# Transformer block: self-attention, cross-attention and feed-forward over 32 batches

A Trainium2 kernel in raw Bass, and a series of changes to it. Each change is traced through the code, then its result is given.

The kernel runs a self-attention pass and a cross-attention pass as 64 pipelined batches, then a feed-forward pass, on five engine streams ordered by semaphores. In each iteration `t` the tensor engine issues four steps: scores for the current batch and the rest of its query-key and value units, value-weighted sums and output projections for earlier batches, and the first query-key units of the next batch. All but the scores share the four 2 KiB banks of `unit_ps`; `BANK_OF` assigns the banks, and `bank_free` makes a new writer wait for the reader of the bank's former content. The Scalar engine evacuates the high part of each query-key and attended result and the Vector engine subtracts it to obtain the remainder, so that scores and output projections use three float32r terms. The Pool engine normalises probabilities and splits weights, and DMAs move rows, weights and transposed blocks.

## The inputs

The reference program's inputs, by name, type and shape:

~~~text
x: float32 [32, 256, 256]
ctx_768: float32 [32, 256, 192]
L0_xattn_ln1_g: float32 [256]
L0_xattn_ln1_b: float32 [256]
L0_xattn_ln2_g: float32 [256]
L0_xattn_ln2_b: float32 [256]
L0_xattn_ln3_g: float32 [256]
L0_xattn_ln3_b: float32 [256]
L0_xattn_sa_wq: float32 [256, 1024]
L0_xattn_sa_wk: float32 [256, 1024]
L0_xattn_sa_wv: float32 [256, 1024]
L0_xattn_sa_wo: float32 [1024, 256]
L0_xattn_sa_bo: float32 [256]
L0_xattn_ca_wq: float32 [256, 1024]
L0_xattn_ca_wk: float32 [192, 1024]
L0_xattn_ca_wv: float32 [192, 1024]
L0_xattn_ca_wo: float32 [1024, 256]
L0_xattn_ca_bo: float32 [256]
L0_xattn_ff_w1: float32 [256, 2048]
L0_xattn_ff_b1: float32 [2048]
L0_xattn_ff_w2: float32 [1024, 256]
L0_xattn_ff_b2: float32 [256]
~~~

## The kernel

This version passes the check below. Parts that the changes do not touch are left out, as marked.

~~~python
from contextlib import ExitStack
from concourse import mybir
F32 = mybir.dt.float32
F32R = mybir.dt.float32r
ALU = mybir.AluOpType
ACT = mybir.ActivationFunctionType
AX_X = mybir.AxisListType.X
P = 128
D = 256
DK = D // P
S = 256
IT = S // P
H = 16
DH = 64
DA = H * DH
PAIRS = H // 2
HALF = PAIRS // 2
BEGUN = 4
WHOLE = 3
FF_WHOLE = 2
STARTING, TURNING = 6, 4
LOADING, FF_LOADING = 12, 12
LOADS_FROM, FF_LOADS_FROM = 3, 3
WARM, WARM_AGAIN = 28, 14
STEPS = PAIRS // 2
SHIFTED_W1, SHIFTED_W2, SHIFTED_ROWS = 32, 80, 16
RING = 4
BLK = 32
NB = P // BLK
ROWS = 2 * IT
BANKS = 4
MOVES = 16 * NB
STAGES = 3
EPS = 1e-5
SCALE = DH ** -0.5
DFF = 4 * D
FT = DFF // P
WCOLS = 2048
QUARTER = WCOLS // 4
FILL, START, SECOND = ("nxt",), ("cur", "nxt"), ("prv", "cur", "nxt")
STEADY, LAST, DRAIN = ("old", "prv", "cur", "nxt"), ("old", "prv", "cur"), ("old", "prv")
LEFT, RIGHT = slice(0, DH), slice(DH, 2 * DH)
STEP_UNITS = (
    ((("qk", 3), "cur"), (("qk", 4), "cur"), (("qk", 5), "cur"), (("wo", 1), "old")),
    ((("a", 0), "prv"), (("a", 1), "prv"), (("a", 2), "prv"), (("a", 3), "prv")),
    ((("qk", 6), "cur"), (("qk", 7), "cur"), (("v", 0, 0), "cur"), (("v", 0, 1), "cur"), (("v", 1, 0), "cur"),
     (("v", 1, 1), "cur"), (("x",), "nxt")),
    ((("qk", 0), "nxt"), (("qk", 1), "nxt"), (("qk", 2), "nxt"), (("wo", 0), "prv")),
)
ORDER = [user for step in STEP_UNITS for user in step]
BANK_OF = {("qk", 3): 3, ("qk", 4): 2, ("qk", 5): 1, ("wo", 1): 0,
           ("a", 0): 3, ("a", 1): 0, ("a", 2): 1, ("a", 3): 2,
           ("qk", 6): 0, ("qk", 7): 3, ("v", 0, 0): 1, ("v", 0, 1): 2, ("v", 1, 0): 0, ("v", 1, 1): 1, ("x",): 3,
           ("qk", 0): 3, ("qk", 1): 2, ("qk", 2): 0, ("wo", 0): 1}
assert set(BANK_OF) == {u for u, _ in ORDER} and len(STEP_UNITS) == STEPS
LAST_ATTENDED = (3, 2, 0, 3)
TURNED, DOWN = 2, (1, 3)
def bank_of(unit):
    return BANK_OF[unit]
def by_tensor(b):
    return isinstance(b, int) and b < WHOLE
def user_before(t, unit, batches):
    place = [u for u, _ in ORDER].index(unit)
    while not isinstance(t, int) or t >= -1:
        place -= 1
        if place < 0:
# ... lines 67 to 77 left out
def units_of(t, n, parts):
    units = [(u, part) for u, part in STEP_UNITS[n] if part in parts and (u != ("x",) or by_tensor(t + 1))]
    early = [(("v", 0, 0), "cur")]
    if parts == FILL:
        return [user for user in units if user[0] != ("qk", 2)]
    if parts == START:
        return [(("qk", 2), "cur")] + units if n == 0 else early if n == 1 else [user for user in units if user not in early]
    return units
def two_steps_before(b, n):
    return (b, n - 2) if n >= 2 else (b - 1, n + 2)
def batch_of(t, part):
    return {"old": t - 2, "prv": t - 1, "cur": t, "nxt": t + 1}[part]
def at_least(eng, sem, value):
    if not (isinstance(value, int) and value <= 0):
        eng.wait_ge(sem, value)
# ... lines 93 to 101 left out
PIECES = (("qk", 0), ("qk", 2), ("qk", 4), ("v", 0), ("qk", 6), ("v", 1), ("wo", 0), ("wo", 1))
QUERIES = (0, 1, 2, 4)
OUTPUT = (6, 7)
# ... lines 105 to 116 left out
def block_kernel(nc, x, ctx, ln1_g, ln1_b, ln2_g, ln2_b, ln3_g, ln3_b, sa_wq, sa_wk, sa_wv, sa_wo, sa_bo,
                 ca_wq, ca_wk, ca_wv, ca_wo, ca_bo, ff_w1, ff_b1, ff_w2, ff_b2, out):
    B = x.shape[0]
    DC = ca_wk.shape[0]
    stack = ExitStack()
    with stack:
        def sb(name, shape, dt=F32):
            return stack.enter_context(nc.sbuf_tensor(name, shape, dt))
        def psum(name, shape):
            return stack.enter_context(nc.psum_tensor(name, shape, F32))
        def sem(name):
            return stack.enter_context(nc.semaphore(name))
        x_sa = nc.dram_tensor("x_sa_dram", (B, S, D), F32).ap()
        x_ca = nc.dram_tensor("x_ca_dram", (B, S, D), F32).ap()
        rows_t = nc.dram_tensor("rows_t_dram", (DK, P, S), F32).ap()
# ... lines 132 to 153 left out
        neg_mean = sb("neg_mean", [P, IT])
        ln_shift = sb("ln_shift", [P, IT])
        zero = sb("zero", [P, IT])
        hT = sb("hT", [P, DK, S])
        hT_hi = sb("hT_hi", [P, 2, DK, S], F32R)
        hT_lo = sb("hT_lo", [P, 2, DK, S], F32R)
        qk = sb("qk", [P, 4 * RING * S + SHIFTED_W2 + 48], F32R)
        qk_hi = qk[:, 0:2 * RING * S].rearrange("p (r a s) -> p r a s", r=RING, a=2)
        qk_lo = qk[:, 2 * RING * S:4 * RING * S].rearrange("p (r a s) -> p r a s", r=RING, a=2)
        v_f = sb("v_f", [P, IT, H, DH])
        probs = sb("probs", [P, 2, ROWS, S])
        neg_max = sb("neg_max", [P, RING, 2 * IT])
        row_sum = sb("row_sum", [P, RING, 2 * IT])
        row_inv = sb("row_inv", [P, RING, 2 * IT])
        blocks = sb("blocks", [P, 2, NB, 2, IT * ROWS * BLK])
        pT = sb("pT", [P, STEPS, NB, 2, IT * ROWS * BLK])
# ... lines 170 to 190 left out
        PARAMS = 16 * 8
# ... lines 192 to 227 left out
        class Attention(NormSemaphores):
            def __init__(self, name):
# ... lines 230 to 249 left out
                self.wo_done = sem(f"{name}_wo_done")
            def bank_free(self, eng, t, unit):
                user = user_before(t, unit, 2 * B)
                if user:
                    (kind, *rest), b = user
                    if kind == "qk":
                        at_least(eng, self.qk_lo, b * PAIRS + rest[0] + 1)
                    elif kind == "v":
                        at_least(eng, self.v_done, b * 4 + 2 * rest[0] + rest[1] + 1)
                    elif kind == "wo":
                        at_least(eng, self.wo_done, b * 2 + rest[0] + 1)
                    elif kind == "a":
                        at_least(eng, self.a_lo_done, b * STEPS + rest[0] + 1)
                    else:
                        at_least(eng, self.h_done, b + 1)
# ... lines 265 to 280 left out
        TOTAL = 2 * B
        def pass_of(b, home):
            return home if not isinstance(b, int) else sa if b < B else ca
        def over_attention(eng, iteration, starting=STARTING, turning=TURNING):
            iteration(-1, FILL, sa)
            iteration(0, START, sa)
            iteration(1, SECOND, sa)
            for t in range(2, starting + 1):
                iteration(t, STEADY, sa)
            with eng.Fori(starting + 1, B - 2, 1) as t:
                iteration(t, STEADY, sa)
            for t in range(B - 2, B + 2 + turning):
                iteration(t, STEADY, sa if t < B else ca)
            with eng.Fori(B + 2 + turning, TOTAL - 2, 1) as t:
                iteration(t, STEADY, ca)
            iteration(TOTAL - 2, STEADY, ca)
            iteration(TOTAL - 1, LAST, ca)
            iteration(TOTAL, DRAIN, ca)
# ... lines 299 to 301 left out
        def attended_bank(b, n):
            return unit_ps[:, LAST_ATTENDED[n] if isinstance(b, int) and b == TOTAL - 1 else bank_of(("a", n)), :]
# ... lines 304 to 310 left out
        def hi_first(t, n):
            return placed(t, n, {(-1, 3): [1], (0, 0): [3], (0, 1): [5]}, {})
# ... lines 313 to 316 left out
        def lo_vector(t, n):
            return {(-1, 2): [0], (-1, 3): [1], (0, 0): [2], (0, 1): [4]}.get((t, n), []) if isinstance(t, int) else []
# ... lines 319 to 322 left out
        def piece_done(eng, ph, piece):
            i = PIECES.index(piece)
            eng.wait_ge(w_lo_done[i], (1 if ph is sa else 2) * len(columns(piece)[0]))
        def by_blocks(t, parts):
            return parts in (STEADY,) and "nxt" in parts
        def rows_ahead(t, parts):
            return parts in (START, STEADY) and not (isinstance(t, int) and t + 2 >= B)
# ... lines 330 to 339 left out
        def blocks_next(t, parts):
            return "nxt" in parts and not by_tensor(t + 1)
        def shuffled(rows):
            return rows.rearrange("p (k c j) -> p k j c", c=BLK, j=NB)
        def straight(rows):
            return rows.rearrange("p (k j c) -> p k j c", c=BLK, j=NB)
        def tiles(a):
            return a.rearrange("(i p) d -> p i d", p=P)
        def f32(a):
            return a.bitcast(F32)
# ... lines 350 to 354 left out
        def _(sp):
# ... lines 356 to 367 left out
            def wait_remainders(times):
                for i, piece in enumerate(PIECES):
                    sp.wait_ge(w_lo_done[i], times * len(columns(piece)[0]))
            def load_cross_weight(slot, quarter):
                w = ca.weights[slot]
# ... lines 373 to 376 left out
                if w.shape[0] == DC and k:
                    sp.dma_start(w_stage[LEFT, slot, cols], w[P:, part]).then_inc(ca_ld, 16)
                    sp.dma_start(w_stage[RIGHT, slot, cols], w[P:, part]).then_inc(ca_ld, 16)
                else:
                    sp.dma_start(w_stage[:, slot, cols], w[k * P:(k + 1) * P, part]).then_inc(ca_ld, 16)
            def load_ff_weight(k, quarter):
                w, cols = ff_weights[k], slice(quarter * QUARTER, (quarter + 1) * QUARTER)
                if (k, quarter) == (0, 0):
                    wait_remainders(2)
                if len(w.shape) == 3:
                    rows = w.shape[1] // 4
                    sp.dma_start(w_stage[:, k, cols].rearrange("p (k n) -> p k n", k=rows),
                                 w[:, quarter * rows:(quarter + 1) * rows, :]).then_inc(ff_ld[k], 16)
                else:
                    sp.dma_start(w_stage[:, k, cols], w[:, cols]).then_inc(ff_ld[k], 16)
            def in_register(value):
                return value if isinstance(value, int) else sp.to_reg(value)
            def load_rows(b, rows):
                normalised, stored = in_register(b), in_register(16 * (b + B + 1))
                sp.wait_ge(ff.ln_done, normalised)
                sp.wait_ge(at.stored, stored)
                sp.dma_start(x_ln[:], rows).then_inc(ff.x_ld, 16)
            def store_row_blocks(sems, b, whole):
                sp.wait_ge(sems.row_blocks, b - whole + 1)
# ... lines 401 to 488 left out
        def _(pe):
            def three(a_hi, a_lo, b_hi, b_lo):
                return [(a_hi, b_hi), (a_hi, b_lo), (a_lo, b_hi)]
            def product(dst, terms, start=True, stop=True):
                for n, (a, b) in enumerate(terms):
                    last = nc.tensor.matmul(dst, a, b, start=start and n == 0, stop=stop and n == len(terms) - 1)
                return last
            def scores(t, m):
                g = t * PAIRS + m
                r = m % RING
                pe.wait_ge(at.qk_lo, g + 1)
                at_least(pe, at.exp_done, g - 1)
                for it in range(IT):
                    rows = slice(it * P, (it + 1) * P)
                    for n, (q, k) in enumerate(((qk_hi, qk_hi), (qk_hi, qk_lo), (qk_lo, qk_hi))):
                        for hd, part in enumerate((LEFT, RIGHT)):
                            last = nc.tensor.matmul(s_ps[:, m % 2, hd, it * S:(it + 1) * S], q[part, r, 0, rows],
                                                    k[part, r, 1, :], start=n == 0, stop=n == 2)
                last.then_inc(at.s_full, 1)
            def attend(b, n, home):
                o = attended_bank(b, n)
                pe.wait_ge(*landed(b, n, home))
                pe.wait_ge(at.v_done, 4 * b + (2 if n < STEPS // 2 else 4))
                for i in range(2):
                    p = pT[:, n, :, i, :].rearrange("p a (j h i c) -> p j h i a c", j=IT, h=2, i=IT)
                    for jt in range(IT):
                        for hd, part in enumerate((LEFT, RIGHT)):
                            last = nc.tensor.matmul(o[part, i * S:(i + 1) * S], v_f[:, jt, 2 * (2 * n + i) + hd, :],
                                                    p[:, jt, hd], start=jt == 0, stop=jt == IT - 1)
                last.then_inc(at.o_full, 1)
            def projection(slot, cols, side, tokens):
# ... lines 520 to 526 left out
                return terms
            def project_out(b, half, it, home):
                ph = pass_of(b, home)
                bank = unit_ps[:, bank_of(("wo", half)), :]
                if it == 0:
                    if isinstance(b, int) and b == ph.first:
                        piece_done(pe, ph, ("wo", half))
                    pe.wait_ge(at.a_lo_done, b * STEPS + 2 * half + 2)
                rows = slice(it * P, (it + 1) * P)
                last = product(bank[:, it * D:(it + 1) * D],
                               [term for m in range(half * HALF, (half + 1) * HALF)
                                for term in three(a_hi[:, m, rows], a_lo[:, m, rows], w_hi[:, 3, m * D:(m + 1) * D],
                                                  w_lo[:, 3, m * D:(m + 1) * D])])
                if it == IT - 1:
                    last.then_inc(at.wo_full, 1)
            def queries(b, m, home):
                ph = pass_of(b, home)
                if m == 0:
                    pe.wait_ge(at.x_lo, b + 1)
                if isinstance(b, int) and b == ph.first and m % 2 == 0:
                    piece_done(pe, ph, ("qk", m))
                product(unit_ps[:, bank_of(("qk", m)), 0:S], projection(0, slice(m * P, (m + 1) * P), 0, slice(0, S)))
            def keys(b, m, home):
                ph = pass_of(b, home)
                if m == 0 and ph.has_ctx:
                    pe.wait_ge(at.ctx_lo, 2 * (b - ph.first + 1))
                product(unit_ps[:, bank_of(("qk", m)), S:2 * S],
                        projection(1, slice(m * P, (m + 1) * P), ph.kv, slice(0, S))).then_inc(at.qk_full, 1)
            def run_unit(t, home, unit, part):
                b = batch_of(t, part)
                ph = pass_of(b, home)
                first = isinstance(b, int) and b == ph.first
                bank = unit_ps[:, bank_of(unit), :]
                at.bank_free(pe, t if (unit, part) in ORDER else t - 1, unit)
                if unit[0] == "qk":
                    queries(b, unit[1], home)
                    keys(b, unit[1], home)
                elif unit[0] == "v":
                    _, c, jt = unit
                    if first and jt == 0:
                        piece_done(pe, ph, ("v", c))
                    rows = slice(jt * P, (jt + 1) * P)
                    cols = slice(c * HALF * P, (c + 1) * HALF * P)
                    product(bank, [(h, w) for w, h in projection(2, cols, ph.kv, rows)]).then_inc(at.v_full, 1)
                elif unit[0] == "wo":
                    for it in range(IT):
                        project_out(b, unit[1], it, home)
                elif unit[0] == "a":
                    attend(b, unit[1], home)
                else:
                    pe.wait_ge(at.ln_done, b + 1)
                    for k in range(DK):
                        for it in range(IT):
                            last = nc.tensor.transpose(bank[:, k * S + it * P:k * S + (it + 1) * P],
                                                       x_n[:, it, k * P:(k + 1) * P], ident[:])
                    last.then_inc(at.x_full, 1)
# ... lines 583 to 592 left out
                                                                              ff_rows_lo[:, parity, k, :])])
                last.then_inc(ff.p_full, 1)
            def down(b, m):
                pe.wait_ge(ff.u_lo, b * FT + m + 1)
                if m == 0:
                    at_least(pe, ff.y_done, IT * b)
                for it, bank in enumerate(unit_ps[:, i, :] for i in DOWN):
                    rows = slice(it * P, (it + 1) * P)
                    last = product(bank[:, 0:D], three(hid_hi[:, m, rows], hid_lo[:, m, rows],
                                                       ff_w2_hi[:, m * D:(m + 1) * D], ff_w2_lo[:, m * D:(m + 1) * D]),
                                   start=m == 0, stop=m == FT - 1)
                    if m == FT - 1:
                        last.then_inc(ff.w2_full, 1)
            def transpose_rows(b, bank):
                pe.wait_ge(ff.ln_done, b + 1)
                for k in range(DK):
                    for it in range(IT):
                        last = nc.tensor.transpose(bank[:, k * S + it * P:k * S + (it + 1) * P],
                                                   x_n[:, it, k * P:(k + 1) * P], ident[:])
                last.then_inc(ff.x_full, 1)
            def end_attention():
# ... lines 614 to 622 left out
                for it in range(IT):
                    project_out(last, 1, it, ca)
            def begin_end(t):
                at.bank_free(pe, t + 1, ("wo", 1))
                for it in range(IT):
                    project_out(t - 1, 1, it, ca)
                pe.wait_ge(at.exp_done, TOTAL * PAIRS)
                transpose_rows(0, s_ps[:, 1, 1, :])
                pe.wait_ge(at.v_done, 4 * t + 4)
                attend(t, 0, ca)
                attend(t, 1, ca)
                pe.wait_ge(at.wo_done, 2 * t)
                attend(t, 2, ca)
            def attention_iteration(t, parts, home):
                if parts == DRAIN:
                    end_attention()
                    return
                for n in range(STEPS):
                    if "cur" in parts:
                        scores(t, 2 * n)
                        scores(t, 2 * n + 1)
                    units = units_of(t, n, parts)
                    if n == 3 and "prv" in parts and "nxt" in parts:
                        if by_tensor(t + 1):
                            run_unit(t, home, ("wo", 0), "prv")
                        for m in range(3):
                            at.bank_free(pe, t, ("qk", m))
                            queries(t + 1, m, home)
                        for m in range(3):
                            keys(t + 1, m, home)
                        if not by_tensor(t + 1):
                            run_unit(t, home, ("wo", 0), "prv")
                    else:
                        for unit, part in units:
                            run_unit(t, home, unit, part)
                    if n == 2 and parts == FILL:
                        keep_busy(WARM_AGAIN)
                    if n == 3 and parts == LAST:
                        begin_end(t)
            def keep_busy(times):
                for _ in range(times):
                    nc.tensor.transpose(unit_ps[:, 1, 0:P], ident[:], ident[:])
            pe.wait_ge(const_ready, 4)
            keep_busy(WARM)
            over_attention(pe, attention_iteration)
            def iteration(t, parts, parity):
                for m in range(FT):
                    if "cur" in parts and not (parts == START and m < BEGUN):
                        hidden(t, m, parity)
                    if m == BEGUN + 1 and parts == START:
                        pe.wait_ge(at.wo_done, 2 * TOTAL)
                        transpose_rows(1, unit_ps[:, TURNED, :])
# ... lines 675 to 684 left out
        def _(act):
            def split_piece(p):
                i = p % len(PIECES)
                act.wait_ge(piece_ld[i], 16 * (2 if p >= len(PIECES) and i in OUTPUT else len(columns(PIECES[i])[0])))
                if p >= len(PIECES):
                    act.wait_ge(ca_ld, 16 * 16)
# ... lines 691 to 704 left out
            def load_rows(sems, ph, b):
# ... lines 706 to 712 left out
                whole = sems is ff or by_tensor(b)
                act.dma_start(x_ln[:], tiles(rows) if whole else rows.rearrange("(p i) d -> p i d", i=IT)).then_inc(sems.x_ld, 16)
            def normalise(sems, b):
                act.wait_ge(sems.x_ld, 16 * (b + 1))
# ... lines 717 to 728 left out
            def scale_rows(b, home):
                g = pass_of(b, home).norm
                act.wait_ge(at.rows_ld, 16 * (b - WHOLE + 1))
                if isinstance(b, int) and b == ca.first:
                    act.wait_ge(rows_scaled, 2)
                act.wait_ge(at.x_lo, b)
                for k in range(DK):
                    op = nc.scalar.activation(hT[:, k, :].rearrange("p (q r i) -> p q i r", q=NB, i=IT),
                                              rows_in[:, k, :].rearrange("p (q i r) -> p q i r", q=NB, i=IT),
                                              ACT.Identity, bias=ln_bias[:, g, k:k + 1], scale=ln_gain[:, g, k:k + 1])
                op.then_inc(at.h_done, 1)
# ... lines 740 to 749 left out
            def attended_hi(b, n):
                act.wait_ge(at.o_full, b * STEPS + n + 1)
                if n % 2 == 0:
                    at_least(act, at.wo_full, 2 * b - 2 + n // 2 + 1)
                nc.scalar.copy(a_hi[:, 2 * n:2 * n + 2, :],
                               attended_bank(b, n).rearrange("p (i s) -> p i s", i=2)).then_inc(at.a_hi_done, 1)
            def split_rows(b, free):
                if free:
                    at_least(act, at.qk_full, b * PAIRS)
                else:
                    at_least(act, at.v_full, 4 * b)
                act.wait_ge(at.h_done, b + 1)
                nc.scalar.copy(hT_hi[:, 0, :, :], hT[:]).then_inc(at.x_hi, 1)
            def split_context(b):
                at_least(act, at.v_full, 4 * b)
                act.wait_ge(at.ctx_ld, 16 * (b - ca.first + 1))
                at_least(act, at.ctx_lo, 2 * (b - ca.first))
                nc.scalar.copy(hT_hi[:, 1, :, :], ctx_in[:]).then_inc(at.ctx_hi, 1)
            def split_unit(t, unit, part):
                b = batch_of(t, part)
                bank = unit_ps[:, bank_of(unit), :]
                if unit[0] == "qk":
                    act.wait_ge(at.qk_full, b * PAIRS + unit[1] + 1)
                    nc.scalar.copy(qk_hi[:, unit[1] % RING, :, :],
                                   bank.rearrange("p (a s) -> p a s", a=2)).then_inc(at.qk_hi, 1)
                elif unit[0] == "v":
                    _, c, jt = unit
                    act.wait_ge(at.v_full, 4 * b + 2 * c + jt + 1)
                    at_least(act, at.o_full, b * STEPS - 2 + 2 * c)
                    nc.scalar.copy(v_f[:, jt, c * PAIRS:(c + 1) * PAIRS, :],
                                   bank.rearrange("p (h d) -> p h d", d=DH)).then_inc(at.v_done, 1)
            def gelu(t, m):
                g = t * FT + m
# ... lines 783 to 786 left out
            def hidden_hi(t, m):
                act.wait_ge(ff.hid_done, t * FT + m + 1)
                nc.scalar.copy(hid_hi[:, m, :], hid[:, m % 2, :]).then_inc(ff.u_hi, 1)
            def rows_hi(b, side):
                act.wait_ge(ff.h_done, b + 1)
                nc.scalar.copy(ff_rows_hi[:, side, :, :], hT[:]).then_inc(ff.x_hi, 1)
            def end_attention():
                last = TOTAL - 1
# ... lines 795 to 803 left out
            def attention_iteration(t, parts, home):
# ... lines 805 to 812 left out
                def apply_norms(n):
                    for sems, _, b, _, m in norms(t, parts, home):
                        if n == m:
                            if sems is ff:
                                act.wait_ge(at.row_blocks, TOTAL - WHOLE)
                            normalise(sems, b)
                for n in range(STEPS):
                    evacuated = [user for user in units_of(t, n, parts) if user[0][0] in ("qk", "v")]
                    early = evacuated[:{0: 2 if parts == START else 1, 1: 1, 2: 1, 3: 2}[n]]
                    late = evacuated[len(early):]
                    if late and late[0][0] == ("qk", 7) and late[1][0] == ("v", 0, 0):
                        late[:2] = late[1::-1]
                    if n == 2 and parts == STEADY:
                        apply_norms(1)
                    if n == 3 and parts == FILL:
                        split_rows(t + 1, False)
                    for p in hi_first(t, n):
                        split_piece(p)
# ... lines 831 to 835 left out
                    if n == 1 and "prv" in parts:
                        attended_hi(t - 1, 0)
                    for user in early:
                        split_unit(t, *user)
                    if "cur" in parts:
                        exponentials(t, 2 * n + 1)
                    if n == 1 and "prv" in parts:
                        for k in range(1, STEPS):
                            attended_hi(t - 1, k)
                    for user in late:
                        if user[0] == ("v", 1, 1) and "nxt" in parts and not in_context:
                            split_rows(t + 1, False)
                        if user[0] == ("v", 1, 0 if in_context else 1) and to_context:
                            split_context(t + 1)
                        split_unit(t, *user)
                        if user[0] == ("qk", 5) and blocks_next(t, parts):
                            scale_rows(t + 1, home)
                        if user[0] == ("qk", 7) and in_context and "nxt" in parts:
                            split_rows(t + 1, True)
                    if parts not in (SECOND, STEADY):
                        apply_norms(n)
                    if n == 2 and parts == SECOND:
# ... lines 858 to 883 left out
        def _(dve):
            def split_queries(p):
                dve.wait_ge(w_hi_done, p + 1)
                nc.vector.scalar_tensor_tensor(columns_of(w_lo, PIECES[p], 0), columns_of(w_stage, PIECES[p], 0), SCALE,
                                               f32(columns_of(w_hi, PIECES[p], 0)), ALU.mult,
                                               ALU.subtract).then_inc(w_lo_done[p], 1)
            def split_ff_weight(k):
                dve.wait_ge(ff_hi_done, k + 1)
                nc.vector.tensor_tensor(ff_w1_lo[:, k, :], w_stage[:, k, :], f32(w_hi[:, k, :]), ALU.subtract).then_inc(ff_lo_done, 1)
            def norm_statistics(ph, b):
                dve.wait_ge(ph.x_ld, 16 * (b + 1))
# ... lines 895 to 901 left out
            def normalise(ph, b):
                whole = isinstance(b, int) and b < FF_WHOLE
                dve.wait_ge(ph.stats_done, b + 1)
                dve.wait_ge(ph.rstd_ready, b + 1)
                for it in range(IT):
                    op = nc.vector.tensor_scalar(shuffled(x_n[:, it, :]) if whole else x_n[:, it, :],
                                                 straight(x_ln[:, it, :]) if whole else x_ln[:, it, :],
                                                 mean_var[:, it, 0:1], rstd[:, it:it + 1], ALU.subtract, ALU.mult)
                op.then_inc(ph.ln_done, 1)
            def transpose_rows(sems, b):
                dve.wait_ge(sems.ln_done, b + 1)
                nc.vector.transpose(row_blocks[:].rearrange("p e (i r) -> p i e r", i=IT),
                                    x_n[:].rearrange("p i (e c) -> p i e c", c=BLK)).then_inc(sems.row_blocks, 1)
# ... lines 915 to 917 left out
            def maxima(t, m):
                dve.wait_ge(at.s_full, t * PAIRS + m + 1)
                nc.vector.tensor_reduce(neg_max[:, m % RING, :], s_ps[:, m % 2, :, :].rearrange("p h (i j) -> p (h i) j", j=S),
                                        AX_X, ALU.max, negate=True).then_inc(at.max_done, 1)
            def invert_sums(t, m):
                dve.wait_ge(at.exp_done, t * PAIRS + m + 1)
                nc.vector.reciprocal(row_inv[:, m % RING, :], row_sum[:, m % RING, :]).then_inc(at.inv_done, 1)
            def transpose_blocks(t, m, home):
                n = m // 2
# ... lines 927 to 933 left out
            def attended_lo(b, n):
                dve.wait_ge(at.a_hi_done, b * STEPS + n + 1)
                nc.vector.tensor_tensor(a_lo[:, 2 * n:2 * n + 2, :], attended_bank(b, n).rearrange("p (i s) -> p i s", i=2),
                                        f32(a_hi[:, 2 * n:2 * n + 2, :]), ALU.subtract).then_inc(at.a_lo_done, 1)
            def qk_remainders(b, m):
                dve.wait_ge(at.qk_hi, b * PAIRS + m + 1)
                nc.vector.tensor_tensor(qk_lo[:, m % RING, :, :],
                                        unit_ps[:, bank_of(("qk", m)), :].rearrange("p (a s) -> p a s", a=2),
                                        f32(qk_hi[:, m % RING, :, :]), ALU.subtract).then_inc(at.qk_lo, 1)
            def scale_inputs(b, home):
                dve.wait_ge(at.x_full, b + 1)
                at_least(dve, at.x_lo, b)
                for k in range(DK):
                    op = scale_shift(pass_of(b, home), k, unit_ps[:, bank_of(("x",)), k * S:(k + 1) * S])
                op.then_inc(at.h_done, 1)
            def x_remainder(b):
                dve.wait_ge(at.x_hi, b + 1)
                nc.vector.tensor_tensor(hT_lo[:, 0, :, :], hT[:], f32(hT_hi[:, 0, :, :]), ALU.subtract).then_inc(at.x_lo, 1)
            def context_remainder(b):
                dve.wait_ge(at.ctx_hi, b - ca.first + 1)
                nc.vector.tensor_tensor(hT_lo[:, 1, 0, :], ctx_in[:, 0, :], f32(hT_hi[:, 1, 0, :]), ALU.subtract).then_inc(at.ctx_lo, 1)
            def project_out(b, half):
                dve.wait_ge(at.wo_full, 2 * b + half + 1)
                if half == 0:
                    dve.wait_ge(at.xrb_done, b + 1)
                    at_least(dve, at.stored, 16 * b)
                else:
                    dve.wait_ge(at.wo_done, 2 * b + 1)
                other = x_out if half else x_rb
                nc.vector.tensor_tensor(x_out[:], unit_ps[:, bank_of(("wo", half)), :].rearrange("p (i d) -> p i d", d=D),
                                        other[:], ALU.add).then_inc(at.wo_done, 1)
# ... lines 965 to 970 left out
            def scale_rows(b):
                dve.wait_ge(ff.rows_ld, 16 * (b - 1))
                for k in range(DK):
                    op = nc.vector.tensor_scalar(hT[:, k, :].rearrange("p (q r i) -> p q i r", q=NB, i=IT),
                                                 rows_in[:, k, :].rearrange("p (q i r) -> p q i r", q=NB, i=IT),
                                                 ln_gain[:, 2, k:k + 1], ln_bias[:, 2, k:k + 1], ALU.mult, ALU.add)
                op.then_inc(ff.h_done, 1)
            def rows_lo(b, side):
                dve.wait_ge(ff.x_hi, b + 1)
                nc.vector.tensor_tensor(ff_rows_lo[:, side, :, :], hT[:], f32(ff_rows_hi[:, side, :, :]), ALU.subtract).then_inc(ff.x_lo, 1)
            def scale_transposed(b, bank):
                dve.wait_ge(ff.x_full, b + 1)
                for k in range(DK):
                    op = scale_shift(ff, k, bank[:, k * S:(k + 1) * S])
                op.then_inc(ff.h_done, 1)
            def scale_context_norm():
                dve.wait_ge(param_ld, PARAMS)
                for a in (ln_gain, ln_bias):
                    nc.vector.tensor_scalar(a[:, ca.norm, :], a[:, ca.norm, :], SCALE, None, ALU.mult).then_inc(rows_scaled, 1)
            def end_attention():
                last = TOTAL - 1
# ... lines 992 to 1009 left out
            def attention_iteration(t, parts, home):
                if parts == DRAIN:
                    end_attention()
                    return
                in_context = parts != FILL and pass_of(t, home).has_ctx
                to_context = "nxt" in parts and pass_of(t + 1, home).has_ctx
                for n in range(STEPS):
                    pairs = [(batch_of(t, part), unit[1]) for unit, part in units_of(t, n, parts) if unit[0] == "qk"]
                    if n == 3 and "nxt" in parts and not in_context:
                        x_remainder(t + 1)
                    if "cur" in parts:
                        maxima(t, 2 * n)
                    if n == 0 and "prv" in parts:
                        qk_remainders(t, 2)
                    if n == 3 and to_context:
                        context_remainder(t + 1)
                    if n and "cur" in parts:
                        transpose_blocks(t, 2 * n - 1, home)
                    elif n == 0 and "prv" in parts:
                        transpose_blocks(t - 1, PAIRS - 1, home)
                    if "cur" in parts:
                        maxima(t, 2 * n + 1)
                    if parts != FILL:
                        for p in lo_vector(t, n):
                            split_queries(p)
                    if "cur" in parts:
                        invert_sums(t, 2 * n)
                    if n == 3 and parts == LAST:
                        split_ff_weight(0)
                    if n == 2 and "prv" in parts:
                        attended_lo(t - 1, 3)
                    for pair in pairs[:{0: 2 if parts == START else 1, 1: 0, 2: 1, 3: 2}[n]]:
                        qk_remainders(*pair)
                    for sems, ph, b, s, _ in norms(t, parts, home):
                        if n == s:
# ... lines 1045 to 1060 left out
                    if n == 1 and "cur" in parts:
                        transpose_blocks(t, 2 * n, home)
                    for pair in pairs[{0: 2 if parts == START else 1, 1: 0, 2: 1, 3: 3}[n]:]:
                        qk_remainders(*pair)
                    if n == 0 and "old" in parts:
                        project_out(t - 2, 1)
                    if n == 3 and "prv" in parts:
                        project_out(t - 1, 0)
                    if n == 2 and "nxt" in parts and in_context:
                        x_remainder(t + 1)
                    if n == 2 and "nxt" in parts and by_tensor(t + 1):
                        if parts == FILL:
                            dve.wait_ge(norm_ld, 16 * 2)
                        scale_inputs(t + 1, home)
                    if n == 2 and blocks_ahead(t, parts):
                        transpose_rows(at, t + 2)
                    if n == 2 and isinstance(t, int) and t == 2:
                        scale_context_norm()
                    if parts == FILL:
                        for p in lo_vector(t, n):
                            split_queries(p)
                    if n == 3 and parts == LAST:
                        project_out(t - 1, 1)
            over_attention(dve, attention_iteration)
            def iteration(t, parts, parity):
                for m in range(FT):
# ... lines 1087 to 1092 left out
                    if m == 0 and by_blocks(t, parts):
                        dve.wait_ge(ff.x_full, 2)
                        normalise(ff, t + 1)
                        transpose_rows(ff, t + 1)
                    if m == 1 and "prv" in parts:
                        dve.wait_ge(ff.xrb_done, t)
                        for it, bank in enumerate(unit_ps[:, b, :] for b in DOWN):
                            dve.wait_ge(ff.w2_full, IT * (t - 1) + it + 1)
                            nc.vector.tensor_tensor(x_out[:, it, :], bank[:, 0:D], x_rb[:, it, :], ALU.add).then_inc(ff.y_done, 1)
                    if m == BEGUN + 1 and parts == START:
                        scale_transposed(1, unit_ps[:, TURNED, :])
                    if m == FT - 4 and by_blocks(t, parts):
                        scale_rows(t + 1)
# ... lines 1106 to 1113 left out
        def _(pool):
            nc.gpsimd.memset(neg_half[:], -0.5).then_inc(const_ready, 1)
            nc.gpsimd.memset(eps[:], EPS).then_inc(const_ready, 1)
            nc.gpsimd.memset(zero[:], 0.0).then_inc(const_ready, 1)
            nc.gpsimd.memset(ident[:], 0.0).then_inc(ident_zero, 1)
            pool.wait_ge(ident_zero, 1)
            nc.gpsimd.affine_select(out=ident[:], in_=ident[:], compare_op=ALU.not_equal, fill=1.0, base=0,
                                    pattern=[[-1, P]], channel_multiplier=1).then_inc(const_ready, 1)
            pool.wait_ge(const_ready, 4)
            def deviation(ph, b):
                pool.wait_ge(ph.stats_done, b + 1)
                nc.gpsimd.tensor_tensor(var_eps[:], mean_var[:, :, 1], eps[:], ALU.add).then_inc(ph.eps_done, 1)
                nc.gpsimd.tensor_tensor(neg_mean[:], zero[:], mean_var[:, :, 0], ALU.subtract).then_inc(ph.eps_done, 1)
                pool.wait_ge(ph.eps_done, 3 * b + 2)
                nc.gpsimd.tensor_tensor(rstd[:], var_eps[:], neg_half[:], ALU.pow).then_inc(ph.eps_done, 1)
# ... lines 1129 to 1136 left out
            def split_piece(p):
                i = p % len(PIECES)
                pool.wait_ge(w_hi_done, p + 1)
                for slot in columns(PIECES[i])[0]:
                    if p >= len(PIECES) or slot > 0:
                        nc.gpsimd.tensor_tensor(columns_of(w_lo, PIECES[i], slot), columns_of(w_stage, PIECES[i], slot % STAGES),
                                                f32(columns_of(w_hi, PIECES[i], slot)), ALU.subtract).then_inc(w_lo_done[i], 1)
            def normalise(t, m):
                pool.wait_ge(at.inv_done, t * PAIRS + m + 1)
                nc.gpsimd.tensor_tensor(probs[:, m % 2, :, :], probs[:, m % 2, :, :],
                                        row_inv[:, m % RING, :].unsqueeze(2).broadcast_to([P, ROWS, S]),
                                        ALU.mult).then_inc(at.norm_done, 1)
            def context_remainders(b):
# ... lines 1150 to 1152 left out
                nc.gpsimd.tensor_tensor(hT_hi[RIGHT, 1, 1, :], ctx_in[RIGHT, 1, :], f32(hT_hi[RIGHT, 1, 1, :]),
                                        ALU.subtract).then_inc(at.ctx_lo, 1)
                pool.wait_ge(at.ctx_lo, 2 * c + 2)
            def hidden_lo(t, m):
                pool.wait_ge(ff.u_hi, t * FT + m + 1)
                nc.gpsimd.tensor_tensor(hid_lo[:, m, :], hid[:, m % 2, :], f32(hid_hi[:, m, :]), ALU.subtract).then_inc(ff.u_lo, 1)
            def end_attention():
                pool.wait_ge(ff_hi_done, 2)
                nc.gpsimd.tensor_tensor(ff_w1_lo[:, 1, :], w_stage[:, 1, :], f32(w_hi[:, 1, :]), ALU.subtract).then_inc(ff_lo_done, 1)
                residual(at, TOTAL - 1, ca.norm)
                pool.wait_ge(ff_hi_done, 3)
                nc.gpsimd.tensor_tensor(ff_w2_lo, w_stage[:, 2, :], f32(ff_w2_hi), ALU.subtract).then_inc(ff_w2_split, 1)
            def attention_iteration(t, parts, home):
                if parts == DRAIN:
# ... lines 1167 to 1198 left out
_INS = ["x", "ctx_768"] + ["L0_xattn_" + n for n in (
    "ln1_g ln1_b ln2_g ln2_b ln3_g ln3_b sa_wq sa_wk sa_wv sa_wo sa_bo ca_wq ca_wk ca_wv ca_wo ca_bo "
    "ff_w1 ff_b1 ff_w2 ff_b2").split()]
_BY_BLOCK = "ln1_g ln1_b ln2_g ln2_b ln3_g ln3_b sa_wq sa_wk sa_wv ca_wq ff_w1".split()
def kernel(**inputs):
# ... lines 1204 to 1209 left out
    for name in _INS:
# ... lines 1211 to 1218 left out
        args.append(nc.dram_tensor(f"in_{name}_dram", a.shape, _mybir.dt.from_np(a.dtype), kind="ExternalInput").ap())
    shape = arrays["in_x_dram"].shape
    args.append(nc.dram_tensor("out_dram", shape, F32, kind="ExternalOutput").ap())
# ... lines 1222 to 1225 left out
~~~

## The check

Each version is built for the chip and then run in the instruction-level simulator with its race detector on. The run must end, and the outputs must be finite and agree with the reference within bounds. A version can fail by a data race (a PSUM bank conflict among them), a semaphore race, a deadlock, NaN or inf, wrong values, a read of memory that it has not written, or a refusal by the build. The simulator fills memory that was never written with NaN and refuses most reads of bytes that still belong to an earlier tile.

## Change 1, to the kernel above

~~~diff
--- before.py
+++ after.py
@@ -23,6 +23,7 @@
 LOADS_FROM, FF_LOADS_FROM = 3, 3
 WARM, WARM_AGAIN = 28, 14
 STEPS = PAIRS // 2
+K_BEHIND_Q, QK_APART, QK_RING = 368, 640, 2688
 SHIFTED_W1, SHIFTED_W2, SHIFTED_ROWS = 32, 80, 16
 RING = 4
 BLK = 32
@@ -157,9 +158,9 @@
         hT = sb("hT", [P, DK, S])
         hT_hi = sb("hT_hi", [P, 2, DK, S], F32R)
         hT_lo = sb("hT_lo", [P, 2, DK, S], F32R)
-        qk = sb("qk", [P, 4 * RING * S + SHIFTED_W2 + 48], F32R)
-        qk_hi = qk[:, 0:2 * RING * S].rearrange("p (r a s) -> p r a s", r=RING, a=2)
-        qk_lo = qk[:, 2 * RING * S:4 * RING * S].rearrange("p (r a s) -> p r a s", r=RING, a=2)
+        qk = sb("qk", [P, 2 * QK_RING], F32R)
+        qk_hi, qk_lo = ([qk[:, o + r * QK_APART:o + r * QK_APART + 2 * K_BEHIND_Q].rearrange("p (a s) -> p a s", a=2)[:, :, 0:S]
+                         for r in range(RING)] for o in (0, QK_RING))
         v_f = sb("v_f", [P, IT, H, DH])
         probs = sb("probs", [P, 2, ROWS, S])
         neg_max = sb("neg_max", [P, RING, 2 * IT])
@@ -502,8 +503,8 @@
                     rows = slice(it * P, (it + 1) * P)
                     for n, (q, k) in enumerate(((qk_hi, qk_hi), (qk_hi, qk_lo), (qk_lo, qk_hi))):
                         for hd, part in enumerate((LEFT, RIGHT)):
-                            last = nc.tensor.matmul(s_ps[:, m % 2, hd, it * S:(it + 1) * S], q[part, r, 0, rows],
-                                                    k[part, r, 1, :], start=n == 0, stop=n == 2)
+                            last = nc.tensor.matmul(s_ps[:, m % 2, hd, it * S:(it + 1) * S], q[r][part, 0, rows],
+                                                    k[r][part, 1, :], start=n == 0, stop=n == 2)
                 last.then_inc(at.s_full, 1)
             def attend(b, n, home):
                 o = attended_bank(b, n)
@@ -770,7 +771,7 @@
                 bank = unit_ps[:, bank_of(unit), :]
                 if unit[0] == "qk":
                     act.wait_ge(at.qk_full, b * PAIRS + unit[1] + 1)
-                    nc.scalar.copy(qk_hi[:, unit[1] % RING, :, :],
+                    nc.scalar.copy(qk_hi[unit[1] % RING],
                                    bank.rearrange("p (a s) -> p a s", a=2)).then_inc(at.qk_hi, 1)
                 elif unit[0] == "v":
                     _, c, jt = unit
@@ -937,9 +938,9 @@
                                         f32(a_hi[:, 2 * n:2 * n + 2, :]), ALU.subtract).then_inc(at.a_lo_done, 1)
             def qk_remainders(b, m):
                 dve.wait_ge(at.qk_hi, b * PAIRS + m + 1)
-                nc.vector.tensor_tensor(qk_lo[:, m % RING, :, :],
+                nc.vector.tensor_tensor(qk_lo[m % RING],
                                         unit_ps[:, bank_of(("qk", m)), :].rearrange("p (a s) -> p a s", a=2),
-                                        f32(qk_hi[:, m % RING, :, :]), ALU.subtract).then_inc(at.qk_lo, 1)
+                                        f32(qk_hi[m % RING]), ALU.subtract).then_inc(at.qk_lo, 1)
             def scale_inputs(b, home):
                 dve.wait_ge(at.x_full, b + 1)
                 at_least(dve, at.x_lo, b)
@@ -1019,8 +1020,6 @@
                         x_remainder(t + 1)
                     if "cur" in parts:
                         maxima(t, 2 * n)
-                    if n == 0 and "prv" in parts:
-                        qk_remainders(t, 2)
                     if n == 3 and to_context:
                         context_remainder(t + 1)
                     if n and "cur" in parts:
@@ -1032,6 +1031,8 @@
                     if parts != FILL:
                         for p in lo_vector(t, n):
                             split_queries(p)
+                    if n == 0 and "prv" in parts:
+                        qk_remainders(t, 2)
                     if "cur" in parts:
                         invert_sums(t, 2 * n)
                     if n == 3 and parts == LAST:
~~~

The change replaces the dense `qk` tile with padded slots, given as lists of views in `qk_hi` and `qk_lo`, and issues `qk_remainders(t, 2)` later in step 0. Two things are to be checked: whether the query and key columns of all `RING` slots stay disjoint inside `qk`, and whether nothing the Vector engine waits for before that call depends on the `qk_lo` count it posts.

Slot `r` of `qk_hi` starts at column 640r. Its 736 columns are cut into two parts of 368, and `[:, :, 0:S]` keeps 256 of each: queries at 640r to 640r+255, keys at 640r+368 to 640r+623. The raw slice reaches 96 columns into the next slot, but those are dropped. Slot 3 slices up to 2656, below 2688, and `qk_lo` ends at 5344 in a tile of 5376. No two slots share a column.

In step 0 `maxima(t, 0)`, `transpose_blocks(t - 1, PAIRS - 1, home)` and `maxima(t, 1)` now come first. The maxima wait for `s_full` of 8t+1 and 8t+2. `scores(t, 1)` needs `qk_lo` 8t+2, posted by `pairs[:2]` in step 3 of the iteration before, and `exp_done` 8t, which belongs to batch t-1, as does the transposed pair. `lo_vector` is empty for t of 1 and above.

The call posts 8t+3. `scores(t, 2)` awaits that in step 1, and `("wo", 1)` awaits it for bank 0; both are issued behind `scores(t, 1)`. Pair 3 still follows, so the counts keep their order and no circle closes.

Verdict: it passes the check.

Result: the version passed the check.

## Change 2, on top of change 1

~~~diff
--- before.py
+++ after.py
@@ -662,7 +662,7 @@
                         begin_end(t)
             def keep_busy(times):
                 for _ in range(times):
-                    nc.tensor.transpose(unit_ps[:, 1, 0:P], ident[:], ident[:])
+                    nc.tensor.transpose(unit_ps[:, 3, 0:P], ident[:], ident[:])
             pe.wait_ge(const_ready, 4)
             keep_busy(WARM)
             over_attention(pe, attention_iteration)
@@ -1020,6 +1020,8 @@
                         x_remainder(t + 1)
                     if "cur" in parts:
                         maxima(t, 2 * n)
+                    if n == 0 and "prv" in parts:
+                        qk_remainders(t, 2)
                     if n == 3 and to_context:
                         context_remainder(t + 1)
                     if n and "cur" in parts:
@@ -1031,8 +1033,6 @@
                     if parts != FILL:
                         for p in lo_vector(t, n):
                             split_queries(p)
-                    if n == 0 and "prv" in parts:
-                        qk_remainders(t, 2)
                     if "cur" in parts:
                         invert_sums(t, 2 * n)
                     if n == 3 and parts == LAST:
~~~

The change points the warm-up transposes of `keep_busy` at bank 3 of `unit_ps` and puts `qk_remainders(t, 2)` back right after the first `maxima` of step 0. Two things are to be checked: whether the `qk_hi` count awaited there is reachable before `maxima(t, 1)`, and whether bank 3 holds no value still to be read whenever `keep_busy` writes it.

`qk_remainders(t, 2)` waits for `qk_hi` of 8t+3. The Scalar engine posts it in step 3 of iteration t-1, where `early` takes pairs 0 and 1 and `late` holds pair 2. That copy waits for `qk_full` 8t+3, which `keys(t, 2)` posts before the tensor engine issues `scores(t, 0)`. Neither step needs a maximum of batch t, so the count is reachable.

In the `FILL` iteration, step 2 runs the unit `("x",)` for batch 0. `BANK_OF` places it in bank 3: four transposes fill columns 0 to 511, and the last one posts `x_full` 1. Directly behind it `keep_busy(WARM_AGAIN)` issues 14 transposes of `ident` into `unit_ps[:, 3, 0:P]`, with no wait in between.

The Vector engine's `scale_inputs(0)` waits for `x_full` 1 only and then reads bank 3. That count covers the 28 warm-up transposes and the four of `x_n`, not the 14 behind them. Read and writes of one bank are unordered, which is a data race, and the identity also lands on columns 0 to 127 of the transposed input.

Verdict: it fails with a data race.

Result: the version failed with a data race.

~~~text
PsumBankConflict: PSUM bank conflict (core 0): DVE READ(unit_ps) and the earlier PE WRITE(unit_ps) both use PSUM bank 7, partitions 0-31, and nothing orders them: the earlier instruction is PE instruction #46 and engine DVE is only synchronized with PE instructions through #32. Two engines may not access one 2048-byte PSUM bank within the same 32-partition quadrant at the same time, reads included and whether or not their bytes overlap (here partitions 0-127 on PE and 0-127 on DVE): the bank is one single-ported RAM per partition and the hardware does not arbitrate. On trn2 the NEFF runs to completion and NRT reports TRAINIUM_NC_ERROR_TYPE_PSUM_COLLISION (NRT_EXEC_COMPLETED_WITH_ERR, code 1004), a colliding read can return corrupted data and a colliding Activation or DVE write is mostly dropped; measured for every pairing of a PE write, an Activation read or write and a DVE read or write in one block, clean across quadrants and across banks. Order the two with a semaphore wait, or put them on different banks. (neuron-cc's scheduler fences such pairs, in a pass concourse does not run; Tile serializes the accesses to each PSUM bank.)
[cut]
~~~

## Change 3, to the kernel above

~~~diff
--- before.py
+++ after.py
@@ -628,8 +628,9 @@
                     project_out(t - 1, 1, it, ca)
                 pe.wait_ge(at.exp_done, TOTAL * PAIRS)
                 transpose_rows(0, s_ps[:, 1, 1, :])
+                pe.wait_ge(at.v_done, 4 * t + 2)
+                attend(t, 0, ca)
                 pe.wait_ge(at.v_done, 4 * t + 4)
-                attend(t, 0, ca)
                 attend(t, 1, ca)
                 pe.wait_ge(at.wo_done, 2 * t)
                 attend(t, 2, ca)
@@ -643,15 +644,12 @@
                         scores(t, 2 * n + 1)
                     units = units_of(t, n, parts)
                     if n == 3 and "prv" in parts and "nxt" in parts:
-                        if by_tensor(t + 1):
-                            run_unit(t, home, ("wo", 0), "prv")
-                        for m in range(3):
-                            at.bank_free(pe, t, ("qk", m))
-                            queries(t + 1, m, home)
-                        for m in range(3):
-                            keys(t + 1, m, home)
-                        if not by_tensor(t + 1):
-                            run_unit(t, home, ("wo", 0), "prv")
+                        at.bank_free(pe, t, ("wo", 0))
+                        project_out(t - 1, 0, 0, home)
+                        run_unit(t, home, ("qk", 0), "nxt")
+                        run_unit(t, home, ("qk", 1), "nxt")
+                        run_unit(t, home, ("qk", 2), "nxt")
+                        project_out(t - 1, 0, 1, home)
                     else:
                         for unit, part in units:
                             run_unit(t, home, unit, part)
~~~

The change puts the next batch's first three query-key units between the two row halves of `project_out(t - 1, 0, ...)` and lowers the `v_done` wait before `attend(t, 0)`. Two things are to be checked: whether the bank of `("wo", 0)` keeps its first half until `wo_full` is posted, and whether every semaphore awaited between the halves can be reached without that `wo_full`.

`project_out(t - 1, 0, 0, home)` fills columns 0 to 255 of bank 1, after `bank_free` has waited for `v_done` 4t+4 of `("v", 1, 1)`. The three units between the halves write banks 3, 2 and 0. The second half's `start` clears accumulation bits over bank 1, but the Trainium skill's page "PSUM — Partial Sum Buffer" states that data outside the output stay. `wo_full` follows `it == IT - 1`, so the first half survives.

The waits ahead of the first half (`v_done`, `a_lo_done` 4t-2 and, for batches 0 and 32, `w_lo_done`) name no query-key unit of batch t+1. Between the halves PE awaits `h_done` t+2 or `qk_lo` 8t+8, `v_done` up to 4t+3, `x_lo` t+2, `ctx_lo`, and `w_lo_done` for batch 32. The Vector engine issues `qk_remainders(t, 7)`, `x_remainder` and `context_remainder` before its `project_out(t - 1, 0)`, which awaits `wo_full` 2t-1. The Scalar engine's `attended_hi(t - 1, n)` asks for at most 2t-2. Pool's `split_piece` awaits `w_hi_done`. No circle closes.

`attend(63, 0)` reads heads 0 to 3, finished at `v_done` 4t+2. Its bank 3 last held `("qk", 7)`, whose `qk_lo` 512 `scores(63, 7)` awaited earlier.

Verdict: it passes the check.

Result: the version passed the check.

## Change 4, to the kernel above

~~~diff
--- before.py
+++ after.py
@@ -1076,6 +1076,8 @@
                         transpose_rows(at, t + 2)
                     if n == 2 and isinstance(t, int) and t == 2:
                         scale_context_norm()
+                    if n == 2 and "nxt" in parts and in_context:
+                        x_remainder(t + 1)
                     if parts == FILL:
                         for p in lo_vector(t, n):
                             split_queries(p)
@@ -1096,7 +1098,7 @@
                         transpose_rows(ff, t + 1)
                     if m == 1 and "prv" in parts:
                         dve.wait_ge(ff.xrb_done, t)
-                        for it, bank in enumerate(unit_ps[:, b, :] for b in DOWN):
+                        for it, bank in enumerate((unit_ps[:, 0, :], unit_ps[:, 1, :])):
                             dve.wait_ge(ff.w2_full, IT * (t - 1) + it + 1)
                             nc.vector.tensor_tensor(x_out[:, it, :], bank[:, 0:D], x_rb[:, it, :], ALU.add).then_inc(ff.y_done, 1)
                     if m == BEGUN + 1 and parts == START:
~~~

The change adds an in-context call of `x_remainder(t + 1)` after `scale_context_norm` in step 2 and names banks 0 and 1 in the Vector engine's feed-forward sum. Two things are to be checked: whether `x_lo` rises by exactly one per batch, as its waiters assume, and whether the banks of `unit_ps` read into `x_out` are those that `down` writes.

The kernel already calls `x_remainder(t + 1)` in step 2 under `"nxt" in parts and in_context`, just before `scale_inputs`, and that call stays. From t = 32 on, each such step therefore runs it twice, first for batch 33. Both calls wait for `x_hi` 34, write the same 512 elements per partition of `hT_lo[:, 0, :, :]` and post `x_lo`.

The second wait is met as soon as the first was, and it does not name the first call's `x_lo`. The Trainium skill's page "VectorE: DVE Perf Modes" states that the DRAIN between Vector instructions is no data-visibility fence. The two writes of `hT_lo` are unordered, a data race. They carry equal values, so the overlap by itself leaves the same remainder.

The surplus count does harm: `x_lo` goes from 33 to 35, and `queries(34, 0)`, which awaits 35, can pass without batch 34's remainder. That follows one iteration later. At the second place `down` fills banks 1 and 3 while the sum reads 0 and 1, a further fault reached only after attention.

Verdict: it fails with a data race.

Result: the version failed with a data race.

~~~text
RaceCondition: Single-core race (core 0)
WRITE(hT_lo) without proper synchronization with prior op WRITE(hT_lo) which is DVE instruction #1457, but this WRITE is only synchronized with DVE instructions through #1451.
Prior Instruction I-12882 : DVE TensorTensor wait:S[at_x_hi]>=34 out=[dt.float32r@hT_lo_set:[[1024, 128], [1, 512]]] in=[dt.float32@hT_set:[[512, 128], [1, 512]], dt.float32@hT_hi_set:[[1024, 128], [1, 512]]] op=AluOpType.subtract  update:S[at_x_lo]++1
Current Instruction I-12886 : DVE TensorTensor wait:S[at_x_hi]>=34 out=[dt.float32r@hT_lo_set:[[1024, 128], [1, 512]]] in=[dt.float32@hT_set:[[512, 128], [1, 512]], dt.float32@hT_hi_set:[[1024, 128], [1, 512]]] op=AluOpType.subtract  update:S[at_x_lo]++1
~~~
